# A change to a kernel

A Trainium2 kernel in raw Bass. Each change is traced through the code before it is run; then its result is given, and at the end why.

## The inputs

From the reference program:

~~~python
kernel_name = 'mk_metaformer_d1_conv_nhwc256_r4_9af472'
~~~

The reference program's inputs, by name, type and shape:

~~~text
x: float32 [2, 32, 32, 64]
L0_conv_W_prep: float32 [64, 1280]
L0_conv_b_prep: float32 [1280]
L0_conv_intrinsic: float32 [8, 15, 15, 65]
L0_conv_W_fin: float32 [256, 64]
L0_conv_b_fin: float32 [64]
L0_ffn_Wr: float32 [64, 8]
L0_ffn_br: float32 [8]
L0_ffn_ln_g: float32 [8, 64]
L0_ffn_ln_b: float32 [8, 64]
L0_ffn_W1: float32 [8, 64, 256]
L0_ffn_b1: float32 [8, 256]
L0_ffn_W2: float32 [8, 256, 64]
L0_ffn_b2: float32 [8, 64]
~~~

## The kernel

This version passes the check below. Parts that the changes do not touch are left out, as marked.

~~~python
import math
from contextlib import ExitStack
import concourse.bass as bass
from concourse import mybir
F32 = mybir.dt.float32
F32R = mybir.dt.float32r
I32 = mybir.dt.int32
BF16 = mybir.dt.bfloat16
ALU = mybir.AluOpType
ACT = mybir.ActivationFunctionType
AX = mybir.AxisListType
P = 128
C = 64
NH, HD = 8, 32
WH = 8
WT = WH * WH
NW = 32
NPAIR = NW // 2
NG = NPAIR // 4
TOK = NW * WT
SIDE = 2 * WH - 1
NREL = SIDE * SIDE
NE, HID = 8, 256
EPS_C, EPS_T, EPS_S = 1e-6, 1e-5, 1e-5
QN, Q, K_, KM, V = range(5)
LAG = 16
SLOT = 8
# ... lines 28 to 41 left out
    plan += [(("v", 0), 6, 1), (("v", 1), 7, 1), (("score", 0), 0, 1), (("score", 1), 1, 1)]
    plan += [(("s", tile), 2 + tile % 4, 1) for tile in range(16)]
    for step in range(LAG + NG * 4 + 2):
        plan += [(u, b, r) for u, b, r in pe_steps(step)]
    return plan
def at_step(j, lag):
    return 4 * j + lag + (1 if j >= 2 and (7 if j == 2 else 8) <= lag < 16 else 0) \
        - (1 if j == 3 and lag == 5 else 0)
def pe_steps(t):
    s = []
    if t < NPAIR:
        if t % 2 == 0:
            s += [(("score", t), 0, 1), (("score", t + 1), 1, 1)] if t else []
            if t + 2 < NPAIR:
                s += [(("v", t + 2), 6, 1), (("v", t + 3), 7, 1)]
    if 1 <= t <= NPAIR:
        s.append((("o", t - 1), 2 + (t - 1) % 2, 1))
    def late(lag, *uses):
        return [((use[0], j) + use[1:], bank, 1) for j in range(NG) if t == at_step(j, lag) for use, bank in uses]
    u = t - LAG
    if u < 0:
        return s + late(5, (("ss",), 4)) + late(9, (("on", 0), 5), (("on", 1), 3)) + late(6, (("st",), 5)) \
            + late(10, (("y",), 4)) + late(13, (("x2",), 6)) + late(14, (("lg",), 7))
    if u < 4 * NG:
        s += [(("h", 4 * u + k), k, 1) for k in range(4)]
    s += late(9, (("on", 0), 6))
    if 1 <= u <= 4 * NG:
        s.append((("e", u - 1), 4 + (u - 1) % 2, 1))
    return s + late(9, (("on", 1), 7)) + late(13, (("x2",), 6)) + late(14, (("lg",), 6 if t == at_step(1, 14) else 7)) \
        + late(10, (("y",), 6)) + late(5, (("ss",), 6)) + late(6, (("st",), 7)) + late(16, (("gt",), 7)) \
        + late(LAG + 5, (("out",), 7))
def metaformer_kernel(nc, x, W_prep, b_prep, rel, rel0, W_fin, b_fin, Wr, br, ln_g, ln_b, W1, b1,
                      W2, b2, out):
    before, at_fill, at_drain = {}, {}, {}
    fills, drains = [0] * 8, [0] * 8
    open_part = {}
# ... lines 78 to 83 left out
        before[use] = (bank, open_part.pop(bank, drains[bank]))
# ... lines 85 to 87 left out
    with ExitStack() as ctx:
        sem = lambda name: ctx.enter_context(nc.semaphore(name))
        bank_filled = [sem(f"bank{b}_filled") for b in range(8)]
        bank_drained = [sem(f"bank{b}_drained") for b in range(8)]
        PS = [ctx.enter_context(nc.psum_tensor(f"PS{b}", [P, 512], F32)) for b in range(8)]
        def filled(*use):
            return bank_filled[at_fill[use][0]], at_fill[use][1]
        def drained(*use):
            return bank_drained[at_drain[use][0]], at_drain[use][1]
        base = 16640
        arena = ctx.enter_context(nc.sbuf_tensor("arena", [P, (229344 - base - 512) // 4], F32))
        cursor = [base]
        def sb(name, shape, dt=F32, at=None):
            size = 2 if dt == BF16 else 4
            for n in shape[1:]:
                size *= n
            size = -(-size // 32) * 32
            where = at if at is not None else cursor
            t = nc.alloc_sbuf_tensor_at(name, shape, dt, offset=where[0])
            where[0] += size
            return t
        XR = sb("XR", [P, NPAIR, C])
        W2s = sb("W2s", [P, 16, C])
        XF = sb("XF", [P, NW, WT])
        XC = sb("XC", [P, TOK])
        WV = sb("WV", [P, 256])
        WF = sb("WF", [P, 2, C])
        W1E = sb("W1E", [P, 4 * HID])
        IDN = sb("IDN", [P, P])
        CEN = sb("CEN", [P, P])
        BFB = sb("BFB", [P, C])
        ONES2 = sb("ONES2", [P, 32])
        TRI = sb("TRI", [P, NE, NE], BF16)
        BP = sb("BP", [P, 10])
# ... lines 122 to 124 left out
        LNG = sb("LNG", [P, NE])
        LNB = sb("LNB", [P, NE])
        BRB = sb("BRB", [P, NE])
        WRs = sb("WRs", [P, NE])
        WRR = sb("WRR", [P, 2, NE], F32R)
        MV = sb("MV", [P, NPAIR, 2])
        RZ = sb("RZ", [P, 3, NG, 4])
        NHALF = sb("NHALF", [P, 32])
        BNS = sb("BNS", [P, 4, 6])
        S2 = sb("S2", [P, 2])
        SEL = sb("SEL", [P, 2, P])
# ... lines 136 to 138 left out
        SCN = sb("SCN", [P, NPAIR, 2, 4, WT])
        sq_at = [cursor[0]]
        SQ = sb("SQ", [P, NPAIR, 512])
        y_at = [cursor[0]]
        Y = sb("Y", [P, SLOT, 8, P])
        late = [cursor[0]]
        TMG = sb("TMG", [P, 16, 512])
        WS = sb("WS", [C, 1024], at=sq_at)
        WT_ = sb("WT_", [P, 4, 2, 2, C], at=sq_at)
        REL = sb("REL", [P, 2, 2, NREL], at=sq_at)
        RB = sb("RB", [P, NREL], at=sq_at)
        TAM = sb("TAM", [P, SLOT, SIDE, SIDE], at=sq_at)
        BPS = sb("BPS", [P, SLOT], at=sq_at)
        VE = sb("VE", [P, NPAIR], at=sq_at)
        RS = sb("RS", [P, NPAIR], at=sq_at)
        RA = sb("RA", [P, NPAIR], at=sq_at)
        BNX = sb("BNX", [P, NPAIR, 6], at=sq_at)
        WARM = sb("WARM", [P, 1], at=sq_at)
        RN = nc.alloc_sbuf_tensor_at("RN", [P, 4], F32, offset=rn_at)
        NB = sb("NB", [P, NPAIR], at=sq_at)
        AT = sb("AT", [P, SLOT, C], at=sq_at)
        XM = sb("XM", [P, NW], at=sq_at)
        HOP = [sb(f"HOP{n}", [P, 512], at=sq_at) for n in range(2)]
        assert sq_at[0] <= y_at[0]
        GB = nc.alloc_sbuf_tensor_at("GB", [P, 2, 4, 512], F32, offset=scn_at[0])
        OR = sb("OR", [P, 8, 4, 2, HD + 1], at=late)
        ON = sb("ON", [P, 4, 2, 4, HD], at=late)
        ONT = sb("ONT", [P, 4, 2, P], at=late)
        VA = sb("VA", [P, 4, 4, 2], at=late)
        VB = sb("VB", [P, 4, 4, 2], at=late)
        RSC = sb("RSC", [P, 4, 4, 2], at=late)
        PX = sb("PX", [P, 4, NE], at=late)
        M1 = sb("M1", [P, 4], at=late)
        AR = sb("AR", [P, 4, NE], at=late)
        PG = [sb(f"PG{n}", [P, NE, 4], at=late) for n in range(2)]
        SR = [sb(f"SR{n}", [P, 512], at=late) for n in range(3)]
        SSB = sb("SSB", [P, 512], at=late)
        LG = sb("LG", [P, 4, NE], at=late)
        PR = sb("PR", [P, 4, NE], at=late)
        Z2 = sb("Z2", [P, 4, 2, C], at=late)
        CG = sb("CG", [P, 4, NE, NE], at=late)
        CE = sb("CE", [P, 4, NE, NE], BF16, at=late)
        cursor[0] = max(cursor[0], late[0])
        BV = [sb(f"BV{n}", [P, 2, 4, 2, HD + 1]) for n in range(4)]
        early, w_at = [cursor[0]], [cursor[0]]
        XN = sb("XN", [P, NPAIR, 2, C], at=early)
        TAN = sb("TAN", [P, SLOT, SIDE, SIDE], at=early)
        TNT = TMG
# ... lines 187 to 191 left out
        HR = [sb(f"HR{n}", [P, 512], at=y_at) for n in range(8)]
        GT = [sb(f"GT{n}", [4 * NE, P], at=y_at) for n in range(2)]
        AC = [sb(f"AC{n}", [P, 512], at=y_at) for n in range(2)]
        GM = sb("GM", [P, 512], at=y_at)
        gates = nc.dram_tensor("gates", [NG, 4, 2, 512], F32).ap()
        moved = nc.dram_tensor("moved", [2, WT * NW, 256], F32).ap()
# ... lines 198 to 201 left out
        lnb_in = sem("lnb_in")
        b1_in = sem("b1_in")
        reln_in = sem("reln_in")
        relm_in = sem("relm_in")
        rel0_in = sem("rel0_in")
        small_in = sem("small_in")
        moved_out = [sem(f"moved_out{half}") for half in range(2)]
        hop_added = sem("hop_added")
        moved_in = sem("moved_in")
        w1r_in = sem("w1r_in")
        result_out = sem("result_out")
        dve_step = sem("dve_step")
        pool_step = sem("pool_step")
# ... lines 215 to 228 left out
        on_ready = sem("on_ready")
        rsc_ready = sem("rsc_ready")
# ... lines 231 to 242 left out
        sqp_ready = sem("sqp_ready")
        w1h_ready = sem("w1h_ready")
        w1l_ready = sem("w1l_ready")
        gate_done = sem("gate_done")
        xb_ready = sem("xb_ready")
        N_SMALL = 9
        N_MOVED = 16 * 16
        def twice(x):
            return x.unsqueeze(1).to_broadcast([P, 2, C])
        block = ctx.enter_context(nc.Block())
        @block.sync
        def _(sp):
            for j in range(2):
                sp.dma_start(XR[:, 4 * j:4 * j + 4, :], x[:, 4 * j:4 * j + 4, :]).then_inc(x_in[j], 16)
            sp.dma_start(WS[:, :], W_prep[:, 0:V * 256]).then_inc(wprep_in, 16)
            sp.dma_start(REL[:, 1, :, :], rel[:, 1, :, :]).then_inc(relm_in, 16)
            sp.dma_start(REL[:, 0, :, :], rel[:, 0, :, :]).then_inc(reln_in, 16)
            for r in range(2):
                sp.dma_start(WV[C * r:C * r + C, :], W_prep[:, V * 256:]).then_inc(wv_in, 16)
            for r in range(2):
                sp.dma_start(W1E[C * r:C * r + C, :].rearrange("p (e h) -> p e h", e=4),
                             W1[:, 4 * r:4 * r + 4, :]).then_inc(w1e_in, 16)
            sp.dma_start(B1[:, :], b1).then_inc(b1_in, 16)
            for dst, src in ((B2[:, :], b2), (LNG[0:C, :], ln_g), (LNG[C:P, :], ln_g),
                             (BFB[:, :], b_fin.partition_broadcast(P)),
                             (BRB[:, :], br.partition_broadcast(P)), (WRs[0:C, :], Wr), (WRs[C:P, :], Wr),
                             (WF[:, :, :], W_fin), (W2s[:, :, :], W2)):
                sp.dma_start(dst, src).then_inc(small_in, 16)
            for d in range(2):
                sp.dma_start(W1R[d * C:d * C + C, :, :], W1).then_inc(w1r_in, 16)
            for tile in range(16):
                sp.wait_ge(*drained("m", tile))
                sp.dma_start(moved.rearrange("g n f -> n g f")[P * tile:P * tile + P, :, :],
                             TMG[:, tile, :].rearrange("p (g f) -> p g f", g=2)).then_inc(moved_out[tile // 8], 16)
            rows = moved.rearrange("g (i w) f -> (g i) w f", w=NW)
            for half in range(2):
                sp.wait_ge(moved_out[half], 16 * 8)
                for k in range(4):
                    for g in range(2):
                        lo = C * g + HD * half
                        sp.dma_start(SCN[lo:lo + HD, 4 * k:4 * k + 4, :, :, :].rearrange("p t b h o -> p (t b h o)"),
                                     rows[lo:lo + HD, 8 * k:8 * k + 8, :].rearrange("p w f -> p (w f)")).then_inc(moved_in, 16)
            def send_gates(j):
                sp.wait_ge(*drained("gt", j))
                if j >= 2:
                    sp.wait_ge(*drained("e", 4 * j - 5))
                sp.dma_start(gates[j].rearrange("a d (q n) -> (a d q) n", q=4), GT[j % 2][:, :]).then_inc(gt_out, 16)
                sp.wait_ge(gt_out, 16 * (j + 1))
                for ep in range(4):
                    if j:
                        sp.wait_ge(gates_in[ep], 32 * j)
                    for d in range(2):
                        sp.dma_start(GB[C * d:C * d + C, j % 2, ep, :],
                                     gates[j, ep, d].partition_broadcast(C)).then_inc(gates_in[ep], 16)
            def send_result(j):
                sp.wait_ge(*drained("out", j))
                sp.dma_start(out[:, 4 * j:4 * j + 4, :], XR[:, 4 * j:4 * j + 4, :]).then_inc(result_out, 16)
            send_gates(0)
            for j in range(1, NG):
                send_gates(j)
                send_result(j - 1)
            send_result(NG - 1)
            sp.wait_ge(result_out, 16 * NG)
        HOPS = (1, 4, 7, 10)
        @block.gpsimd
        def _(pool):
            n = [0]
            def step(ins):
                n[0] += 1
                ins.then_inc(pool_step, 1)
                pool.wait_ge(pool_step, n[0])
# ... lines 314 to 316 left out
            G = nc.gpsimd
# ... lines 318 to 320 left out
            step(pool.memset(CEN[C:P, C:P], -1.0 / WT))
            pool.tensor_tensor(CEN[:, :], CEN[:, :], IDN[:, :], ALU.add).then_inc(consts_ready, 1)
            pool.wait_ge(bp_in, 16)
            G.tensor_scalar(BPS[:, :], BP[:, 0:SLOT], 1.0 / C, None, ALU.mult).then_inc(bps_ready, 1)
            step(pool.memset(NHALF[:, :], -0.5))
            step(G.tensor_tensor(S2[:, :], IDN[:, 0:2], IDN[:, HD:HD + 2], ALU.add))
            for h in range(2, 4):
                step(G.tensor_tensor(S2[:, :], S2[:, :], IDN[:, HD * h:HD * h + 2], ALU.add))
            G.tensor_scalar(SEL[:, :, :], S2[:, :].unsqueeze(2).to_broadcast([P, 2, P]), 1.0 / C, None,
                            ALU.mult).then_inc(sel_ready, 1)
            for part, cols in enumerate((slice(0, 8), slice(8, NPAIR))):
                pool.wait_ge(mvx_ready, part + 1)
# ... lines 333 to 406 left out
            def begin(*use):
                bank, count = before[use]
                if count:
                    pe.wait_ge(bank_drained[bank], count)
                return PS[bank]
            def end(ins, *use):
                ins.then_inc(bank_filled[at_fill[use][0]], 1)
            def shift_bias():
                for r in range(2):
                    begin("b1", r)
                for e in range(4):
                    for c in range(2):
                        for r in range(2):
                            rows = slice(C * r, C * r + C)
                            m = nc.tensor.matmul(PS[4 + r][:, 2 * e + c:2 * e + c + 1],
                                                 W1E[rows, e * HID + c * P:e * HID + c * P + P],
                                                 LNB[rows, 4 * r + e:4 * r + e + 1], start=True, stop=True)
                            if (e, c) == (3, 1):
                                end(m, "b1", r)
            def weights():
                begin("wt")
                weight_bias(6, SLOT)
                warm(7)
                pe.wait_ge(wprep_in, 16)
                weight_products(6, SLOT).then_inc(km_ready, 1)
            def weight_bias(lo, hi):
                nc.tensor.matmul(PS[6][:, C * lo:C * hi], IDN[:, :], BPS[:, lo:hi].unsqueeze(2).to_broadcast([P, hi - lo, C]),
                                 start=True, stop=False)
            def weight_products(lo, hi):
                ps = PS[6]
                for n_ in range(lo, hi):
                    m = nc.tensor.matmul(ps[:, n_ * C:n_ * C + C], WS[:, n_ * P:n_ * P + P], CEN[0:C, 0:C],
                                         start=False, stop=(n_ in (5, 7)))
                return m
            def warm(times):
                for _ in range(times):
                    nc.tensor.matmul(PS[7][:, 0:P], IDN[:, :], IDN[:, :], start=True, stop=True)
# ... lines 444 to 461 left out
            def products():
                for g in range(2):
                    for h in range(4):
                        rows = slice(HD * h, HD * h + HD)
                        ps = begin("a", h) if g == 0 else PS[4 + h]
                        m = nc.tensor.matmul(ps[:, g * C:g * C + C], WT_[rows, Q, g, :, :].rearrange("p d c -> p (d c)"),
                                             WT_[rows, K_, g, 0, :], start=True, stop=True)
                        if g == 1:
                            end(m, "a", h)
# ... lines 471 to 497 left out
            def turned(tile):
                pe.wait_ge(*drained("n", tile))
                ps = begin("s", tile)
                for h in range(4):
                    m = nc.tensor.transpose(ps[:, h * P:h * P + P], TNT[:, tile, h * P:h * P + P], IDN[:, :])
                end(m, "s", tile)
            def values(t):
                for a in range(2):
                    begin("v", t + a)
                for b in range(2):
                    for g in range(2):
                        for a in range(2):
                            rows = slice(C * a, C * a + C)
                            lo = (2 * (t + a) + b) * WT
                            m = nc.tensor.matmul(PS[6 + a][C * g:C * g + C, b * P:b * P + P], XC[rows, lo:lo + WT],
                                                 WV[rows, g * P:g * P + P], start=True, stop=True)
                            if b + g == 2:
                                end(m, "v", t + a)
# ... lines 516 to 584 left out
            def weighted(t):
                pe.wait_ge(*drained("score", t))
                pe.wait_ge(*drained("v", t))
                ps = begin("o", t)
                for h in range(4):
                    for b in range(2):
                        dst = ps[b * C:b * C + C, h * 66:h * 66 + 66]
                        m = nc.tensor.matmul(dst, SR[t % 3][:, (2 * h + b) * C:(2 * h + b) * C + C],
                                             BV[t % 4][:, b, h, :, :].rearrange("p g d -> p (g d)"),
                                             start=True, stop=True)
                end(m, "o", t)
            def squares(j):
                pe.wait_ge(sq_ready, 2 * j + 2)
                pe.wait_ge(sqp_ready, 2 * j + 2)
                ps = begin("ss", j)
                for q in range(4):
                    m = nc.tensor.matmul(ps[32 * q:32 * q + 32, :], ONES2[:, :], SQ[:, 4 * j + q, :],
                                         start=True, stop=True)
                end(m, "ss", j)
            def hidden(n):
                u, r = divmod(n, 4)
                j, ep = divmod(u, 4)
                c, d = divmod(r, 2)
                col = (2 * ep + d) * HID + c * P
                ps = begin("h", n)
                nc.tensor.matmul(ps[:, :], W1H[:, col:col + P], X2[:, j * 512:j * 512 + 512], start=True, stop=False)
                end(nc.tensor.matmul(ps[:, :], W1L[:, col:col + P], X2[:, j * 512:j * 512 + 512],
                                     start=False, stop=True), "h", n)
            def down(u):
                ep = u % 4
                ps = begin("e", u)
                for c in range(2):
                    pe.wait_ge(*drained("h", 4 * u + 2 * c))
                    pe.wait_ge(*drained("h", 4 * u + 2 * c + 1))
                    for d in range(2):
                        m = nc.tensor.matmul(ps[d * C:d * C + C, :], W2s[:, 2 * (2 * ep + d) + c, :],
                                             HR[(4 * u + 2 * c + d) % 8][:, :], start=(c == 0), stop=(c == 1),
                                             skip_group_check=True)
                end(m, "e", u)
# ... lines 624 to 716 left out
        def copy_table(engine, copy, kind, h):
            engine.wait_ge(*filled(kind, h))
            bank = before[(kind, h)][0]
            src = PS[bank][:, 0:2 * NREL].rearrange("p (g r) -> p g r", g=2)
            if kind == "tn":
                src = src[:, :, ::-1]
            if kind == "tn":
                dst = TAN[:, 2 * h:2 * h + 2, :, :].rearrange("p g y x -> p g (y x)")
            else:
                dst = TAM[:, :, :, :].rearrange("p (g h) y x -> p g h (y x)", g=2)[:, :, h, :]
            copy(dst, src).then_inc(bank_drained[bank], 1)
        def copy_moved(engine, copy, tile):
            b = before[("m", tile)][0]
            engine.wait_ge(*filled("m", tile))
            copy(TMG[:, tile, :], PS[b][:, :]).then_inc(bank_drained[b], 1)
        def store_turn(engine, copy, tile):
            b = before[("n", tile)][0]
            engine.wait_ge(*filled("n", tile))
            copy(TNT[:, tile, :], PS[b][:, :]).then_inc(bank_drained[b], 1)
        def store_keys(engine, copy, n):
            part, slot = divmod(n, SLOT)
            bank = before[("yk", n)][0]
            engine.wait_ge(*filled("yk", n))
            copy(Y[:, slot, 4 * part:4 * part + 4, :].rearrange("p k o -> p (k o)"), PS[bank][:, :])\
                .then_inc(bank_drained[bank], 1)
        @block.scalar
        def _(act):
            A = nc.scalar.activation
# ... lines 745 to 754 left out
            def act_copy(dst, src):
                return A(dst, src, ACT.Copy)
            act.wait_ge(km_ready, 1)
            def weight_copies(lo, hi):
                for d in range(2):
                    last = A(WT_[:, lo:hi, :, d, :], PS[6][:, P * lo:P * hi].rearrange("p (k g c) -> p k g c", g=2, c=C),
                             ACT.Copy)
                return last
            weight_copies(KM, KM + 1).then_inc(wt_ready, 1)
            def normalised(part, qs):
                act.wait_ge(rx_ready, part)
                for q in qs:
                    last = A(XN[:, q, :, :], twice(XR[:, q, :]), ACT.Identity, scale=RS[:, q:q + 1], bias=NB[:, q:q + 1])
                last.then_inc(xn2_ready, 1)
# ... lines 769 to 772 left out
            for j in (1, 0):
                b = before[("xt", j)][0]
                act.wait_ge(*filled("xt", j))
                A(XF[:, 8 * j:8 * j + 8, :].rearrange("p w o -> p (w o)"), PS[b][:, :], ACT.Copy,
                  bias=1.0).then_inc(bank_drained[b], 1)
            act.wait_ge(*filled("wt"))
            weight_copies(QN, KM).then_inc(bank_drained[6], 1)
            for tile in range(0, 16, 2):
                copy_moved(act, act_copy, tile)
# ... lines 782 to 784 left out
                if tile == 8:
                    for h in range(4):
                        act.wait_ge(*filled("a", h))
                        A(AT[:, :, :].rearrange("p (g h) c -> p g h c", g=2)[:, :, h, :],
                          PS[4 + h][:, 0:P].rearrange("p (g c) -> p g c", g=2),
                          ACT.Copy).then_inc(bank_drained[4 + h], 1)
            act.wait_ge(small_in, 16 * N_SMALL)
            A(WRR[:, 0, :], WRs[:, :], ACT.Copy).then_inc(wrh_ready, 1)
            def high_weights(e):
                A(W1H[:, e * HID:e * HID + HID], W1R[:, e, :], ACT.Copy,
                  scale=LNG[:, e:e + 1]).then_inc(w1h_ready, 1)
            act.wait_ge(w1r_in, 32)
            for j in (2, 3):
                act.wait_ge(*filled("xt", j))
            for m in range(8):
                store_keys(act, act_copy, 2 * m)
                if m % 2:
                    high_weights(m // 2)
            for half in range(2):
                act.wait_ge(moved_out[half], 16 * 8)
            for m in range(8):
                store_turn(act, act_copy, 2 * m)
                if m % 2:
                    high_weights(4 + m // 2)
            def value_copies(tv):
                if tv < 4:
                    act.wait_ge(bv_zeroed, tv + 1)
                else:
                    act.wait_ge(*filled("o", tv - 4))
                b = 6 + tv % 2
                act.wait_ge(*filled("v", tv))
                for g in range(2):
                    last = A(BV[tv % 4][g * C:g * C + C, :, :, g, 0:HD].rearrange("p b h d -> p (b h) d"),
                             PS[b][g * C:g * C + C, 0:256].rearrange("p (n d) -> p n d", d=HD), ACT.Copy)
                last.then_inc(bank_drained[b], 1)
            value_copies(0)
            value_copies(1)
            for k in range(4):
# ... lines 823 to 825 left out
                act.wait_ge(*filled("s", HOPS[k]))
                A(HOP[k % 2][:, :], PS[b][:, :], ACT.Copy).then_inc(bank_drained[b], 1)
            def hidden_act(n):
                u, r = divmod(n, 4)
                ep = u % 4
                c, d = divmod(r, 2)
                col = 2 * (2 * ep + d) + c
                act.wait_ge(*filled("h", n))
                if n >= 8:
                    act.wait_ge(*filled("e", u - 2))
                b = n % 4
                A(HR[n % 8][:, :], PS[b][:, :], ACT.Gelu, bias=B1P[:, col:col + 1]).then_inc(bank_drained[b], 1)
            def high_half(t):
                for j in range(NG):
                    if t == at_step(j, 13):
                        act.wait_ge(*filled("x2", j))
                        b = before[("x2", j)][0]
                        A(X2[:, 512 * j:512 * j + 512], PS[b][:, :], ACT.Copy).then_inc(x2hi_ready, 1)
            def output_transposed(t):
                for j in range(NG):
                    if t != at_step(j, 9):
                        continue
                    for half in range(2):
                        act.wait_ge(*filled("on", j, half))
                        b = before[("on", j, half)][0]
                        if half == 0 and j >= 1:
                            act.wait_ge(*filled("y", j - 1))
                        A(ONT[:, 2 * half:2 * half + 2, :, :].rearrange("p q g o -> p (q g o)"), PS[b][:, :],
                          ACT.Copy).then_inc(bank_drained[b], 1)
            def sums_copied(j):
                if j >= 1:
                    act.wait_ge(*filled("st", j - 1))
                act.wait_ge(*filled("ss", j))
                b = before[("ss", j)][0]
                A(SSB[:, :], PS[b][:, :], ACT.Copy).then_inc(bank_drained[b], 1)
            def tokens_normalised(j):
                act.wait_ge(rz_ready, 2 * j + 1)
                for q in range(4):
                    last = A(Z2[:, q, :, :], twice(XR[:, 4 * j + q, :]), ACT.Identity, scale=RZ[:, 0, j, q:q + 1],
                             bias=RN[:, q:q + 1])
                last.then_inc(z2_ready, 1)
            def router_tanh(j):
                act.wait_ge(arg_ready, j + 1)
                A(PX[:, :, :], AR[:, :, :], ACT.Tanh).then_inc(tanh_ready, 1)
            for t in range(LAG + 4 * NG + 1):
# ... lines 871 to 873 left out
                if 1 <= t <= NPAIR:
                    a = t - 1
                    if a >= 8:
                        act.wait_ge(on_ready, a - 7)
                    act.wait_ge(*filled("o", a))
                    A(OR[:, a % 8, :, :, :].rearrange("p h w d -> p (h w d)"), PS[2 + a % 2][:, 0:264],
                      ACT.Copy).then_inc(bank_drained[2 + a % 2], 1)
                if t in (5, 9, 13):
                    sums_copied((t - 5) // 4)
                if t < LAG:
                    output_transposed(t)
                    high_half(t)
                if t < NPAIR and t % 2 == 0:
                    act.wait_ge(*drained("score", t))
                    A(SQ[:, t, :], SR[t % 3][:, :], ACT.Square).then_inc(sq_ready, 1)
                u = t - LAG
                if 0 <= u < 4 * NG:
                    if u == 0:
                        act.wait_ge(*filled("score", NPAIR - 1))
                        act.wait_ge(*drained("b1", 0))
                        act.wait_ge(*drained("b1", 1))
# ... lines 895 to 906 left out
        def _(dve):
            n = [0]
            def step(ins):
                n[0] += 1
                ins.then_inc(dve_step, 1)
                dve.wait_ge(dve_step, n[0])
            V_ = nc.vector
            def moments(xin, j):
                for q in range(4):
                    last = V_.bn_stats(BNS[:, q, :], xin[:, q, :])
                step(last)
                for q in range(4):
                    last = V_.bn_aggr(MV[:, 4 * j + q, :], BNS[:, q, :])
                return last
# ... lines 921 to 929 left out
            def normalised(part, qs):
                dve.wait_ge(rs_ready, part)
                for q in qs:
                    last = V_.scalar_tensor_tensor(out=XN[:, q, :, :], in0=twice(XR[:, q, :]), scalar=MV[:, q, 0:1],
                                                   in1=RS[:, q:q + 1].unsqueeze(2).to_broadcast([P, 2, C]),
                                                   op0=ALU.subtract, op1=ALU.mult)
                last.then_inc(xn_ready, 1)
# ... lines 937 to 941 left out
            for j in (3, 2):
                b = before[("xt", j)][0]
                dve.wait_ge(*filled("xt", j))
                V_.tensor_scalar(XF[:, 8 * j:8 * j + 8, :].rearrange("p w o -> p (w o)"), PS[b][:, :], 1.0, None,
                                 ALU.add).then_inc(bank_drained[b], 1)
            def window_sums(j):
                dve.wait_ge(*drained("xt", j))
                V_.tensor_reduce(XM[:, 8 * j:8 * j + 8], XF[:, 8 * j:8 * j + 8, :], AX.X, ALU.add).then_inc(xm_ready, 1)
            for tile in range(1, 16, 2):
                copy_moved(dve, V_.tensor_copy, tile)
# ... lines 952 to 955 left out
            def low_weights(e):
                dve.wait_ge(w1h_ready, e + 1)
                cols = slice(e * HID, e * HID + HID)
                V_.scalar_tensor_tensor(out=W1L[:, cols], in0=W1R[:, e, :], scalar=LNG[:, e:e + 1],
                                        in1=W1H[:, cols].bitcast(F32), op0=ALU.mult,
                                        op1=ALU.subtract).then_inc(w1l_ready, 1)
# ... lines 962 to 964 left out
                    low_weights(m // 2 - 1)
            dve.wait_ge(b1_in, 16)
            for r in range(2):
                dve.wait_ge(*filled("b1", r))
                V_.tensor_tensor(B1P[:, 8 * r:8 * r + 8], PS[4 + r][:, 0:8], B1[:, 8 * r:8 * r + 8],
                                 ALU.add).then_inc(bank_drained[4 + r], 1)
            for half in range(2):
                dve.wait_ge(moved_out[half], 16 * 8)
            for m in range(8):
                store_turn(dve, V_.tensor_copy, 2 * m + 1)
                if m % 2 == 0:
                    low_weights(3 + m // 2)
            low_weights(7)
            dve.wait_ge(moved_in, N_MOVED)
            for tile in range(16):
                if tile in HOPS:
# ... lines 981 to 984 left out
                V_.tensor_tensor(part, PS[b][:, :].rearrange("p (h u w) -> p w h u", h=4, u=4), part,
                                 ALU.add).then_inc(bank_drained[b], 1)
            dve.wait_ge(*drained("s", 12))
            dve.wait_ge(*drained("s", 13))
            dve.wait_ge(*drained("s", 14))
            dve.wait_ge(*drained("s", 15))
            dve.wait_ge(hop_added, 4)
            def inverse_root(y, v, work):
                guess = 0x5F3759DF + 0.5 * math.log2(WT - 1) * 2.0 ** 23
                step(V_.tensor_scalar(y.bitcast(I32), v.bitcast(I32), -0.5, guess, ALU.mult, ALU.add))
                for n_ in range(3):
                    step(V_.scalar_tensor_tensor(out=work, in0=y, scalar=-0.5 / (WT - 1), in1=y, op0=ALU.mult,
                                                 op1=ALU.mult))
                    step(V_.tensor_tensor(work, work, v, ALU.mult))
                    last = V_.scalar_tensor_tensor(out=y, in0=work, scalar=1.5, in1=y, op0=ALU.add, op1=ALU.mult)
                    if n_ < 2:
                        step(last)
                return last
            def score_variance(t):
                for j in range(NG):
                    if t != at_step(j, 7):
                        continue
                    q0 = (4 * j) % 8
                    flat = lambda m: m[:, :, :, :].rearrange("p q h g -> p (q h g)")
                    dve.wait_ge(*drained("o", 4 * j + 3))
                    sums = OR[:, q0:q0 + 4, :, :, HD].rearrange("p q h w -> p q (h w)")
                    step(V_.scalar_tensor_tensor(out=VA[:, :, :, :].rearrange("p q h w -> p q (h w)"), in0=sums,
                                                 scalar=-1.0 / WT, in1=sums, op0=ALU.mult, op1=ALU.mult))
                    dve.wait_ge(*filled("st", j))
                    b = before[("st", j)][0]
                    ss = PS[b][:, :].rearrange("p (h q r) -> p q h r", h=4, q=4)[:, :, :, 0:2]
                    V_.tensor_tensor(VB[:, :, :, :], ss, VA[:, :, :, :], ALU.add).then_inc(bank_drained[b], 1)
                    dve.wait_ge(*drained("st", j))
                    step(V_.tensor_scalar(flat(VB), flat(VB), 0.0, EPS_S * (WT - 1), ALU.max, ALU.add))
                    if j >= 1:
                        dve.wait_ge(on_ready, 4 * j)
                    inverse_root(flat(RSC), flat(VB), flat(VA)).then_inc(rsc_ready, 1)
                    dve.wait_ge(rsc_ready, j + 1)
            def logits(j):
                dve.wait_ge(*filled("lg", j))
                b = before[("lg", j)][0]
                parts = PS[b][:, 0:64].rearrange("p (q k e) -> p q k e", q=4, k=2)
                step(V_.tensor_copy(LG[:, :, :], parts[:, :, 0, :]))
                V_.tensor_tensor(LG[:, :, :], LG[:, :, :], parts[:, :, 1, :], ALU.add)\
                    .then_inc(bank_drained[b], 1)
                dve.wait_ge(*drained("lg", j))
                dve.wait_ge(rz_ready, 2 * j + 2)
                step(V_.tensor_tensor(LG[:, :, :], LG[:, :, :],
                                      RZ[:, 2, j, :].unsqueeze(2).to_broadcast([P, 4, NE]), ALU.mult))
                step(V_.tensor_tensor(LG[:, :, :], LG[:, :, :],
                                      BRB[:, :].unsqueeze(1).to_broadcast([P, 4, NE]), ALU.add))
                step(V_.tensor_reduce(M1[:, :], LG[:, :, :], AX.X, ALU.max))
                step(V_.tensor_tensor(LG[:, :, :], LG[:, :, :], M1[:, :].unsqueeze(2).to_broadcast([P, 4, NE]),
                                      ALU.subtract))
            def router(j):
                other = LG[:, :, :].unsqueeze(2).to_broadcast([P, 4, NE, NE])
                own = LG[:, :, :].unsqueeze(3).to_broadcast([P, 4, NE, NE])
                flat = lambda m: m[:, :, :, :].rearrange("p q e f -> p q (e f)")
                step(V_.tensor_tensor(CG[:, :, :, :], other, own, ALU.subtract))
                step(V_.scalar_tensor_tensor(out=flat(CE), in0=flat(CG), scalar=0.0,
                                             in1=TRI[:, :, :].rearrange("p e f -> p (e f)").unsqueeze(1)
                                             .to_broadcast([P, 4, NE * NE]),
                                             op0=ALU.is_equal, op1=ALU.mult))
                step(V_.scalar_tensor_tensor(out=flat(CG), in0=flat(CG), scalar=0.0, in1=flat(CE),
                                             op0=ALU.is_gt, op1=ALU.add))
                step(V_.tensor_reduce(PR[:, :, :], CG[:, :, :, :], AX.X, ALU.add))
                step(V_.tensor_scalar(PR[:, :, :], PR[:, :, :], 1.5, 0.5, ALU.is_lt, ALU.mult))
                step(V_.tensor_tensor(AR[:, :, :], PR[:, :, :], LG[:, :, :], ALU.mult))
                step(V_.tensor_reduce(M1[:, :], AR[:, :, :], AX.X, ALU.add))
                V_.tensor_tensor(AR[:, :, :], LG[:, :, :], M1[:, :].unsqueeze(2).to_broadcast([P, 4, NE]),
                                 ALU.subtract).then_inc(arg_ready, 1)
            def gate(u):
# ... lines 1057 to 1065 left out
                V_.scalar_tensor_tensor(out=dst[:, :], in0=PS[b][:, :], scalar=B2[:, ep:ep + 1],
                                        in1=GB[:, j % 2, ep, :], op0=ALU.add, op1=ALU.mult).then_inc(bank_drained[b], 1)
                if ep and u < 4 * NG - 1:
                    dve.wait_ge(*drained("e", u))
                    V_.tensor_tensor(AC[j % 2][:, :], AC[j % 2][:, :], GM[:, :], ALU.add).then_inc(gate_done, 1)
            def gate_pair(j):
                dve.wait_ge(tanh_ready, j + 1)
                if j >= 2:
                    dve.wait_ge(*filled("gt", j - 2))
                    dve.wait_ge(gt_out, 16 * (j - 1))
                V_.scalar_tensor_tensor(out=PG[j % 2][:, :, :].rearrange("p e q -> p q e"), in0=PX[:, :, :],
                                        scalar=1.0, in1=PR[:, :, :], op0=ALU.add, op1=ALU.mult).then_inc(gates_ready, 1)
            def gates_turned(j):
                b = before[("gt", j)][0]
                dve.wait_ge(*filled("gt", j))
                V_.tensor_copy(GT[j % 2][:, :], PS[b][0:4 * NE, 0:P]).then_inc(bank_drained[b], 1)
            def residual(j):
                x1 = XR[:, 4 * j:4 * j + 4, :]
                dve.wait_ge(*filled("y", j))
                b = before[("y", j)][0]
                V_.tensor_tensor(x1, PS[b][:, 0:256].rearrange("p (q c) -> p q c", q=4), x1,
                                 ALU.add).then_inc(bank_drained[b], 1)
                dve.wait_ge(*drained("y", j))
                moments(x1, j).then_inc(mv_ready, 1)
            def tokens_normalised(j):
                dve.wait_ge(rz_ready, 2 * j + 1)
                if j >= 1:
                    dve.wait_ge(*filled("x2", j - 1))
                for q in range(4):
                    n_ = 4 * j + q
                    last = V_.scalar_tensor_tensor(out=Z2[:, q, :, :], in0=twice(XR[:, n_, :]), scalar=MV[:, n_, 0:1],
                                                   in1=RZ[:, 0, j, q:q + 1].unsqueeze(2).to_broadcast([P, 2, C]),
                                                   op0=ALU.subtract, op1=ALU.mult)
                last.then_inc(z2_ready, 1)
            def low_half(j):
                dve.wait_ge(x2hi_ready, j + 1)
                lo = X2[C:P, 512 * j:512 * j + 512]
                b = before[("x2", j)][0]
                V_.tensor_tensor(lo, PS[b][C:P, :], lo.bitcast(F32), ALU.subtract).then_inc(bank_drained[b], 1)
            def result(j):
                y = XR[:, 4 * j:4 * j + 4, :]
                dve.wait_ge(*filled("out", j))
                b = before[("out", j)][0]
                parts = PS[b][:, :].rearrange("p (q d c) -> p q d c", q=4, d=2)
                step(V_.tensor_tensor(y, parts[:, :, 0, :], y, ALU.add))
                V_.tensor_tensor(y, parts[:, :, 1, :], y, ALU.add).then_inc(bank_drained[b], 1)
            for t in range(LAG + 4 * NG + 6):
                u = t - LAG - 2
# ... lines 1114 to 1118 left out
                for tv in (t, t + 1) if t < NPAIR and t % 2 == 0 else ():
                    if tv >= 3:
                        dve.wait_ge(*filled("o", tv - 3))
                        dve.wait_ge(sqp_ready if tv % 2 == 0 else sq_ready, (tv - 3) // 2 + 1)
                    dve.wait_ge(*filled("score", tv))
                    V_.tensor_tensor(SR[tv % 3][:, :].rearrange("p (h b o) -> p h b o", h=4, b=2),
                                     PS[tv % 2][:, :].rearrange("p (h b o) -> p h b o", h=4, b=2),
                                     SCN[:, tv, :, :, :].rearrange("p b h o -> p h b o"),
                                     ALU.add).then_inc(bank_drained[tv % 2], 1)
                for j in range(NG):
                    if t == 4 * j + LAG:
                        gate_pair(j)
                for j in range(NG):
                    if t == at_step(j, 13):
                        low_half(j)
                    if t == at_step(j, 11):
                        residual(j)
                    if j and t == at_step(j, 12):
                        tokens_normalised(j)
                for j in range(NG):
                    if t == at_step(j, 14):
                        logits(j)
                        if j >= 2:
                            router(j)
                    if j < 2 and t == 4 * j + 15:
                        router(j)
                for j in range(NG):
                    if t == 4 * j + LAG:
                        gates_turned(j)
                score_variance(t)
def kernel(**inputs):
    import numpy as np
    import concourse.bacc as bacc
    from concourse.bass_utils import run_bass_kernel_spmd
    a = {k: np.asarray(v) for k, v in inputs.items()}
    rel = a["L0_conv_intrinsic"].reshape(2, 4, NREL, 1 + 2 * HD)
    arrays = {
        "x": a["x"].reshape(2, 4, WH, 2, 2, WH, C).transpose(4, 2, 5, 0, 1, 3, 6).reshape(P, NPAIR, C),
        "W_prep": a["L0_conv_W_prep"],
        "b_prep": a["L0_conv_b_prep"].reshape(10, P).T,
        "rel": rel[..., 1:].reshape(2, 4, NREL, 2, HD).transpose(1, 4, 3, 0, 2).reshape(P, 2, 2, NREL),
        "rel0": rel[..., 0].reshape(NH, NREL),
        "W_fin": a["L0_conv_W_fin"].reshape(2, P, C).transpose(1, 0, 2),
        "b_fin": a["L0_conv_b_fin"],
        "Wr": a["L0_ffn_Wr"],
        "br": a["L0_ffn_br"],
        "ln_g": a["L0_ffn_ln_g"].T,
        "ln_b": a["L0_ffn_ln_b"].T,
        "W1": a["L0_ffn_W1"].transpose(1, 0, 2),
        "b1": a["L0_ffn_b1"].reshape(2 * NE, P).T,
        "W2": a["L0_ffn_W2"].reshape(2 * NE, P, C).transpose(1, 0, 2),
        "b2": a["L0_ffn_b2"].reshape(4, P).T,
    }
    arrays = {k: np.ascontiguousarray(v) for k, v in arrays.items()}
    nc = bacc.Bacc("TRN2", target_bir_lowering=False, num_devices=1)
    args = [nc.dram_tensor(f"in_{k}", v.shape, mybir.dt.from_np(v.dtype), kind="ExternalInput").ap()
            for k, v in arrays.items()]
    out = nc.dram_tensor("out", (P, NPAIR, C), F32, kind="ExternalOutput").ap()
    metaformer_kernel(nc, *args, out)
    r = run_bass_kernel_spmd(nc, [{f"in_{k}": v for k, v in arrays.items()}], core_ids=[0])
    y = np.asarray(r.results[0]["out"]).reshape(2, WH, WH, 2, 4, 2, C)
    return np.ascontiguousarray(y.transpose(3, 4, 1, 5, 0, 2, 6).reshape(2, 32, 32, C))
~~~

## The check

Each version is built for the chip and then run in the instruction-level simulator with its race detector on. The run must end, and the outputs must be finite and agree with the reference within bounds. A version can fail by a data race, a semaphore race, a deadlock, NaN or inf, wrong values, a read of memory that it has not written, or a refusal by the build. The simulator fills memory that was never written with NaN and refuses most reads of bytes that still belong to an earlier tile.

## Change 1, to the kernel above

~~~diff
--- before.py
+++ after.py
@@ -45,8 +45,11 @@
         plan += [(u, b, r) for u, b, r in pe_steps(step)]
     return plan
 def at_step(j, lag):
-    return 4 * j + lag + (1 if j >= 2 and (7 if j == 2 else 8) <= lag < 16 else 0) \
-        - (1 if j == 3 and lag == 5 else 0)
+    if j < 2 or lag >= 16:
+        return 4 * j + lag
+    if j == 2:
+        return 8 + lag + (0 if lag < 6 else 2 if lag < 8 else 1)
+    return 12 + lag + (0 if lag < 8 else 1)
 def pe_steps(t):
     s = []
     if t < NPAIR:
@@ -60,15 +63,15 @@
         return [((use[0], j) + use[1:], bank, 1) for j in range(NG) if t == at_step(j, lag) for use, bank in uses]
     u = t - LAG
     if u < 0:
-        return s + late(5, (("ss",), 4)) + late(9, (("on", 0), 5), (("on", 1), 3)) + late(6, (("st",), 5)) \
-            + late(10, (("y",), 4)) + late(13, (("x2",), 6)) + late(14, (("lg",), 7))
+        return s + late(4, (("ss",), 4)) + late(5, (("st",), 5)) + late(9, (("on", 0), 4), (("on", 1), 3)) \
+            + late(14, (("lg",), 7)) + late(10, (("y",), 4)) + late(13, (("x2",), 6))
     if u < 4 * NG:
         s += [(("h", 4 * u + k), k, 1) for k in range(4)]
     s += late(9, (("on", 0), 6))
     if 1 <= u <= 4 * NG:
         s.append((("e", u - 1), 4 + (u - 1) % 2, 1))
     return s + late(9, (("on", 1), 7)) + late(13, (("x2",), 6)) + late(14, (("lg",), 6 if t == at_step(1, 14) else 7)) \
-        + late(10, (("y",), 6)) + late(5, (("ss",), 6)) + late(6, (("st",), 7)) + late(16, (("gt",), 7)) \
+        + late(10, (("y",), 6)) + late(4, (("ss",), 6)) + late(5, (("st",), 7)) + late(16, (("gt",), 7)) \
         + late(LAG + 5, (("out",), 7))
 def metaformer_kernel(nc, x, W_prep, b_prep, rel, rel0, W_fin, b_fin, Wr, br, ln_g, ln_b, W1, b1,
                       W2, b2, out):
@@ -205,7 +208,7 @@
         relm_in = sem("relm_in")
         rel0_in = sem("rel0_in")
         small_in = sem("small_in")
-        moved_out = [sem(f"moved_out{half}") for half in range(2)]
+        moved_out = sem("moved_out")
         hop_added = sem("hop_added")
         moved_in = sem("moved_in")
         w1r_in = sem("w1r_in")
@@ -246,7 +249,7 @@
         gate_done = sem("gate_done")
         xb_ready = sem("xb_ready")
         N_SMALL = 9
-        N_MOVED = 16 * 16
+        N_MOVED = 16 * 8
         def twice(x):
             return x.unsqueeze(1).to_broadcast([P, 2, C])
         block = ctx.enter_context(nc.Block())
@@ -273,15 +276,12 @@
             for tile in range(16):
                 sp.wait_ge(*drained("m", tile))
                 sp.dma_start(moved.rearrange("g n f -> n g f")[P * tile:P * tile + P, :, :],
-                             TMG[:, tile, :].rearrange("p (g f) -> p g f", g=2)).then_inc(moved_out[tile // 8], 16)
+                             TMG[:, tile, :].rearrange("p (g f) -> p g f", g=2)).then_inc(moved_out, 16)
             rows = moved.rearrange("g (i w) f -> (g i) w f", w=NW)
-            for half in range(2):
-                sp.wait_ge(moved_out[half], 16 * 8)
-                for k in range(4):
-                    for g in range(2):
-                        lo = C * g + HD * half
-                        sp.dma_start(SCN[lo:lo + HD, 4 * k:4 * k + 4, :, :, :].rearrange("p t b h o -> p (t b h o)"),
-                                     rows[lo:lo + HD, 8 * k:8 * k + 8, :].rearrange("p w f -> p (w f)")).then_inc(moved_in, 16)
+            sp.wait_ge(moved_out, 16 * 16)
+            for k in range(NPAIR // 2):
+                sp.dma_start(SCN[:, 2 * k:2 * k + 2, :, :, :].rearrange("p t b h o -> p (t b h o)"),
+                             rows[:, 4 * k:4 * k + 4, :].rearrange("p w f -> p (w f)")).then_inc(moved_in, 16)
             def send_gates(j):
                 sp.wait_ge(*drained("gt", j))
                 if j >= 2:
@@ -800,8 +800,7 @@
                 store_keys(act, act_copy, 2 * m)
                 if m % 2:
                     high_weights(m // 2)
-            for half in range(2):
-                act.wait_ge(moved_out[half], 16 * 8)
+            act.wait_ge(moved_out, 16 * 16)
             for m in range(8):
                 store_turn(act, act_copy, 2 * m)
                 if m % 2:
@@ -878,8 +877,8 @@
                     act.wait_ge(*filled("o", a))
                     A(OR[:, a % 8, :, :, :].rearrange("p h w d -> p (h w d)"), PS[2 + a % 2][:, 0:264],
                       ACT.Copy).then_inc(bank_drained[2 + a % 2], 1)
-                if t in (5, 9, 13):
-                    sums_copied((t - 5) // 4)
+                if t in (4, 8, 12):
+                    sums_copied((t - 4) // 4)
                 if t < LAG:
                     output_transposed(t)
                     high_half(t)
@@ -968,8 +967,7 @@
                 dve.wait_ge(*filled("b1", r))
                 V_.tensor_tensor(B1P[:, 8 * r:8 * r + 8], PS[4 + r][:, 0:8], B1[:, 8 * r:8 * r + 8],
                                  ALU.add).then_inc(bank_drained[4 + r], 1)
-            for half in range(2):
-                dve.wait_ge(moved_out[half], 16 * 8)
+            dve.wait_ge(moved_out, 16 * 16)
             for m in range(8):
                 store_turn(dve, V_.tensor_copy, 2 * m + 1)
                 if m % 2 == 0:
@@ -989,37 +987,36 @@
             dve.wait_ge(*drained("s", 14))
             dve.wait_ge(*drained("s", 15))
             dve.wait_ge(hop_added, 4)
-            def inverse_root(y, v, work):
+            flat = lambda m: m[:, :, :, :].rearrange("p q h g -> p (q h g)")
+            def newton(n_):
+                y, v, work = flat(RSC), flat(VB), flat(VA)
+                step(V_.scalar_tensor_tensor(out=work, in0=y, scalar=-0.5 / (WT - 1), in1=y, op0=ALU.mult, op1=ALU.mult))
+                step(V_.tensor_tensor(work, work, v, ALU.mult))
+                last = V_.scalar_tensor_tensor(out=y, in0=work, scalar=1.5, in1=y, op0=ALU.add, op1=ALU.mult)
+                if n_ < 2:
+                    step(last)
+                return last
+            def score_variance(j):
+                q0 = (4 * j) % 8
+                dve.wait_ge(*drained("o", 4 * j + 3))
+                sums = OR[:, q0:q0 + 4, :, :, HD].rearrange("p q h w -> p q (h w)")
+                step(V_.scalar_tensor_tensor(out=VA[:, :, :, :].rearrange("p q h w -> p q (h w)"), in0=sums,
+                                             scalar=-1.0 / WT, in1=sums, op0=ALU.mult, op1=ALU.mult))
+                dve.wait_ge(*filled("st", j))
+                b = before[("st", j)][0]
+                ss = PS[b][:, :].rearrange("p (h q r) -> p q h r", h=4, q=4)[:, :, :, 0:2]
+                V_.tensor_tensor(VB[:, :, :, :], ss, VA[:, :, :, :], ALU.add).then_inc(bank_drained[b], 1)
+                dve.wait_ge(*drained("st", j))
+                step(V_.tensor_scalar(flat(VB), flat(VB), 0.0, EPS_S * (WT - 1), ALU.max, ALU.add))
+                if j >= 1:
+                    dve.wait_ge(on_ready, 4 * j)
                 guess = 0x5F3759DF + 0.5 * math.log2(WT - 1) * 2.0 ** 23
-                step(V_.tensor_scalar(y.bitcast(I32), v.bitcast(I32), -0.5, guess, ALU.mult, ALU.add))
-                for n_ in range(3):
-                    step(V_.scalar_tensor_tensor(out=work, in0=y, scalar=-0.5 / (WT - 1), in1=y, op0=ALU.mult,
-                                                 op1=ALU.mult))
-                    step(V_.tensor_tensor(work, work, v, ALU.mult))
-                    last = V_.scalar_tensor_tensor(out=y, in0=work, scalar=1.5, in1=y, op0=ALU.add, op1=ALU.mult)
-                    if n_ < 2:
-                        step(last)
-                return last
-            def score_variance(t):
-                for j in range(NG):
-                    if t != at_step(j, 7):
-                        continue
-                    q0 = (4 * j) % 8
-                    flat = lambda m: m[:, :, :, :].rearrange("p q h g -> p (q h g)")
-                    dve.wait_ge(*drained("o", 4 * j + 3))
-                    sums = OR[:, q0:q0 + 4, :, :, HD].rearrange("p q h w -> p q (h w)")
-                    step(V_.scalar_tensor_tensor(out=VA[:, :, :, :].rearrange("p q h w -> p q (h w)"), in0=sums,
-                                                 scalar=-1.0 / WT, in1=sums, op0=ALU.mult, op1=ALU.mult))
-                    dve.wait_ge(*filled("st", j))
-                    b = before[("st", j)][0]
-                    ss = PS[b][:, :].rearrange("p (h q r) -> p q h r", h=4, q=4)[:, :, :, 0:2]
-                    V_.tensor_tensor(VB[:, :, :, :], ss, VA[:, :, :, :], ALU.add).then_inc(bank_drained[b], 1)
-                    dve.wait_ge(*drained("st", j))
-                    step(V_.tensor_scalar(flat(VB), flat(VB), 0.0, EPS_S * (WT - 1), ALU.max, ALU.add))
-                    if j >= 1:
-                        dve.wait_ge(on_ready, 4 * j)
-                    inverse_root(flat(RSC), flat(VB), flat(VA)).then_inc(rsc_ready, 1)
-                    dve.wait_ge(rsc_ready, j + 1)
+                step(V_.tensor_scalar(flat(RSC).bitcast(I32), flat(VB).bitcast(I32), -0.5, guess, ALU.mult, ALU.add))
+                newton(0)
+            def score_roots(j):
+                newton(1)
+                newton(2).then_inc(rsc_ready, 1)
+                dve.wait_ge(rsc_ready, j + 1)
             def logits(j):
                 dve.wait_ge(*filled("lg", j))
                 b = before[("lg", j)][0]
@@ -1128,11 +1125,18 @@
                 for j in range(NG):
                     if t == 4 * j + LAG:
                         gate_pair(j)
+                for j in range(2):
+                    if t == at_step(j, 15):
+                        router(j)
+                for j in range(NG):
+                    if t == at_step(j, 11):
+                        residual(j)
+                for j in range(NG):
+                    if t == at_step(j, 7):
+                        score_roots(j)
                 for j in range(NG):
                     if t == at_step(j, 13):
                         low_half(j)
-                    if t == at_step(j, 11):
-                        residual(j)
                     if j and t == at_step(j, 12):
                         tokens_normalised(j)
                 for j in range(NG):
@@ -1140,12 +1144,12 @@
                         logits(j)
                         if j >= 2:
                             router(j)
-                    if j < 2 and t == 4 * j + 15:
-                        router(j)
                 for j in range(NG):
                     if t == 4 * j + LAG:
                         gates_turned(j)
-                score_variance(t)
+                for j in range(NG):
+                    if t == at_step(j, 6):
+                        score_variance(j)
 def kernel(**inputs):
     import numpy as np
     import concourse.bacc as bacc
~~~

### Trace

1. The hunks, in order.
 - `at_step` is rewritten. It drives bank plan and engine loops.
 - `pe_steps`, early branch: `ss` at lag 4 (bank 4), `st` at lag 5 (bank 5), `on 0` moves from bank 5 to bank 4, and `lg` is listed before `y` and `x2`.
 - `pe_steps`, later branch: `ss` at 4 (bank 6), `st` at 5 (bank 7).
 - `moved_out` becomes one semaphore, and `N_MOVED` becomes 16*8.
 - SP: one wait of 256, then eight DMAs into SCN on 128 partitions.
 - ACT and DVE: one wait on `moved_out` at 256.
 - ACT: `sums_copied` at t = 4, 8, 12.
 - DVE: `inverse_root` is split into `newton`, `score_variance` and `score_roots`; buffers VA, VB, RSC.
 - DVE loop: order of router, residual, score_roots, low_half, tokens_normalised and score_variance.

2. `at_step` by hand. Old: j=0,1 gives 4j+lag. Old j=2 adds 1 for lags 7..15; old j=3 adds 1 for 8..15 and takes 1 at lag 5. New j=2: lag 4→12, 5→13, 6→16, 7→17, 9→18, 10→19, 11→20, 13→22, 14→23, 15→24. New j=3: 4→16, 5→17, 6→18, 7→19, 9→22, 10→23, 11→24, 13→26, 14→27. Lags of 16 and more are unchanged. For j=3, `ss` falls at 16, whereas ACT's literal `(4, 8, 12)` covers only j=0,1,2. Old j=3 `ss` at lag 5 was 16, also outside `(5, 9, 13)`, so that copy sits in the left-out lines at t=16. The new value 16 agrees with the old one, and this count is consistent.

3. Do PE's own call sites follow? PE's step loop is in lines 624 to 716, left out, and the diff does not touch them. If PE used `at_step(j, 5)` literally for `squares`, it would issue `ss` at the old lag while the plan expects lag 4. The printed `pe_steps` builds a list of uses, and PE may dispatch from that list; the reorder of `lg` in the list suggests that order there is executed order. The deciding lines are left out.

4. Is the PE order in a step legal, with the list as issue order? At t=14 the early list has `lg 0` (lag 14), `y 1` (lag 10). At t=13: `st 2` (13), `on 1` (lag 9, t=13), `x2 0` (13). At t=9: `st 1` (9), then `on 0 of j=0`. At t=5: of the late uses, `st 0` alone. Bank 4 uses by t: `ss 0` at 4, `ss 1` at 8, `on 0 j=0` at 9, `y 0` at 10, `ss 2` at 12, `on 0 j=1` at 13, `y 1` at 14. Bank 5: `st` at 5, 9, 13. Each bank is reused after the drain count held in `before`.

5. Do those drains arrive without a cycle? `ss 1` in bank 4 at t=8 is drained by ACT `sums_copied(1)` at ACT t=8, which waits `filled st 0` (PE t=5). `on 0` for j=0 at t=9 needs that drain. `y 0` at t=10 needs `on 0` drained by ACT `output_transposed` at t=9. `ss 2` at t=12 needs `y 0` drained by DVE residual(0) at DVE t=11. `on 0` j=1 at t=13 needs `ss 2` drained by ACT t=12, which waits `filled st 1` (t=9). `y 1` at 14 follows. No wait points forward.

6. Does `squares(j)` at lag 4 have its inputs? It waits `sq_ready` ≥ 2j+2 and `sqp_ready` ≥ 2j+2. ACT squares even t, after `sums_copied` in the same step: group 0 needs t=0 and t=2, done before ACT t=4. GpSimd handles odd t: 1 and 3. DVE adds scores tv=t,t+1 at even t, so score 2 and 3 are added at t=2. Group 1 needs 4..7, added by t=6. ACT at t=4 waits `filled ss 0`, which needs squares 0 and 2, done earlier, and Pool's squares of 1 and 3, whose producers are DVE adds at t=0,2. DVE's add of tv=3 waits `filled o 0`, which PE issues at t=1. No dependence reaches ACT t=4.

7. DVE adds at t=4: tv=4 waits `filled o 1` and tv=5 waits `filled o 2`. PE issues `o 2` at t=3, before `ss 0` at t=4, so PE is not blocked ahead of it. Score bank fills 4 and 5 are listed at t=4 before `ss 0`.

8. `score_variance(0)` is now at DVE t=6, waiting `drained o 3` (ACT t=4) and `filled st 0` (PE t=5). ACT t=4 order: OR copy first, then `sums_copied`. PE's `st 0` at t=5 needs SSB from ACT t=4. Both precede. For j=1 at t=10: `drained o 7` (ACT t=8), `filled st 1` (PE t=9), and `on_ready` ≥ 4. `on_ready` counts normalisations of group 0, consumed by `on 0` at PE t=9; the roots come from `score_roots(0)` at DVE t=7. Before DVE t=10 that is done, so the wait is met.

9. Does splitting the Newton work let VA, VB or RSC be overwritten? `score_variance(0)` t=6, `score_roots(0)` t=7; (1) at 10, 11; (2) at 16, 17; (3) at 18, 19. No two groups overlap, and within one step roots precede variance. `newton(0)` ends with `step(last)`; `newton(1)` likewise; `newton(2)` increments `rsc_ready`, and DVE waits j+1. RSC is rewritten only after `on_ready` ≥ 4j, so its readers have finished. The guess is written into RSC through a `step`. Arithmetic is unchanged: three iterations in all.

10. Group 3: variance at DVE t=18 waits `on_ready` ≥ 12, that is, group 2's normalisation, whose roots come at t=17. `filled st 3`: PE t=17, after `ss 3` at t=16. `ss 3` uses bank 6, `st 3` bank 7. Bank 6 then holds `on 0 j=2` at t=18, `y 2` at 19, `on 0 j=3` at 22 beside `x2 2` at 22, `y 3` at 23, with `lg` in bank 7 at 23. At t=18 `on 0` needs `rsc_ready` 3 from DVE t=17. DVE t=17 order: `score_roots(2)`, then `low_half` 1 (lag 13, j=1, t=17). Bank 6 at t=17 holds `x2 1`, drained by DVE t=17 before `on 0 j=2` at t=18; `lg 1` at t=18 is listed after `on 0`, in bank 6. `lg 1` then is drained by DVE `logits(1)` at t=18, and `y 2` at t=19 follows. But the listed order at t=18 places `on 0`, `e 1`, `on 1`, then `lg`: ACT drains `on 0` at t=18 before `lg 1`. No cycle.

11. DVE t=18: logits(1) comes before variance(3). `lg 1` needs `x2 1` and ACT's `high_half` of t=17, and bank 6 drained of `on 0 j=2`, which needs the ONs made by Pool from `rsc_ready` 3 at DVE t=17. Met. DVE t=16: variance(2) comes after gate_pair(0), gates_turned(0), and waits `st 2` from PE t=13 and `drained o 11` at ACT t=12. Met; `on_ready` ≥ 8 comes from roots(1) at t=11. `gt 0` at t=16 is bank 7, before `st 3` at 17; DVE drains it at t=16 in `gates_turned(0)`, ahead of variance(2).

12. `router` at `at_step(j, 15)` for j<2 gives t=15 and 19, as before. It now precedes residual (old residual first). At t=19, router(1) reads LG from logits(1) at t=18. gate_pair(1) is at t=20. residual(2) at t=20 precedes tokens_normalised(2) at t=21. At t=15, residual(1) follows router(0). LG, AR, PR are read by router before the next logits at t=18; PX by gate_pair(0) at t=16 reads PR from router(0). logits(2) with router(2) run at t=23 and gate_pair(1) was at t=20; logits(3) with router(3) at t=27 follows gate_pair(2) at t=24. PR order holds.

13. `moved_out`: sixteen DMAs, each +16, total 256, and every wait is for 256. Since the full sum is awaited, no partial count can satisfy it; the Trainium skill warns against a threshold that later DMAs' early increments can meet, and 256 is the whole stream. Leftover waits on `moved_out[half]` in an unseen line would break, but all printed uses changed.

14. SCN loads: `range(NPAIR // 2)` is k=0..7, each `[128, 2*512]`; source `rows[:, 4k:4k+4, :]` is 4*256=1024 values. `rows` has (2*64)=128 rows of w=32, so w reaches 32 at k=7. Eight DMAs on `moved_in`: 128 = 16*8 = `N_MOVED`. DVE waits for all. The old form covered the same elements: k=0..3, 8 w's for 4 t's. Mapping per t is equal. HOP and TNT: `store_turn` overwrites TMG only after 256, so DMA reads of TMG have landed. The SCN scores address may alias GB, but GB is written later by `send_gates`, after drained `gt 0`, at t=16 or later; GB covers SCN's first 16 KiB (t=0..7), read by DVE at t≤6. Unchanged.

15. XR and `Z2`: ACT `tokens_normalised(0)` waits `rz_ready`; unaffected. ACT at t=12 `sums_copied(2)` waits `filled ss 2`, PE t=12, which needs bank 4 drained of `y 0` by DVE t=11 and squares of 8..11. Those adds come at DVE t=8,10, and DVE t=10 variance(1) waits `st 1`, earlier. DVE t=10's add of tv=11 waits `o 8` (PE t=9) and `sq_ready` ≥ 5 (ACT square of t=8, after ACT t=8's `sums_copied(1)`). Met.

16. Weighing: the printed waits form no forward cycle, sums and shapes match, and arithmetic is unchanged. The riskiest new access is `on 0` sharing bank 4 with `ss` and `y`, closed by `pe.wait_ge(bank_drained[bank], count)` in `begin`. The residual risk is in left-out PE, ACT and Pool lines that must follow the new lags. The forecast is a pass.

Verdict before the run: it passes the check (chance of passing: 77 in 100).

### Result

The version deadlocked.

~~~text
DeadlockException: Deadlock detected!
simulate(): machine quiescent with 22 timeline(s) still parked — deadlock:
  core 0 I-1552: parked on SemWait { wait: SyncWait { sync_type: semaphore, id: 115, ant_name: Some("bank7_drained"), wait_mode: sem_ge_imm, wait_value: Some(18), wait_reg: None }, receive_overhead_ns: 29 }
  core 0 I-218: parked on SemWait { wait: SyncWait { sync_type: semaphore, id: 115, ant_name: Some("bank7_drained"), wait_mode: sem_ge_imm, wait_value: Some(20), wait_reg: None }, receive_overhead_ns: 0 }
  core 0 I-2266: parked on SemWait { wait: SyncWait { sync_type: semaphore, id: 107, ant_name: Some("bank7_filled"), wait_mode: sem_ge_imm, wait_value: Some(19), wait_reg: None }, receive_overhead_ns: 8 }
  core 0 I-2826: parked on SemWait { wait: SyncWait { sync_type: semaphore, id: 106, ant_name: Some("bank6_filled"), wait_mode: sem_ge_imm, wait_value: Some(20), wait_reg: None }, receive_overhead_ns: 7 }
[cut]
~~~

## Trying a fix

The cut message parks PE (I-1552) on `bank7_drained` 18, ACT (I-2266) on `bank7_filled` 19, DVE (I-2826) on `bank6_filled` 20 and SP (I-218) on `bank7_drained` 20. Which engine owns each is likely, read from the order of the blocks. In `pe_steps`, bank 7 runs `gt 0` (t=16), `st 3` (17), `on 1` of group 2 (18), `gt 1` (20): 17 to 20. Bank 6's fill 20 is `lg 1`. `on 1` needs `st 3` drained, which `score_variance(3)` does at DVE t=18, but after `logits(1)`. That waits for `lg 1`, planned behind `on 1`. Moving `st` to lag 5 put `st 3` ahead of `on 1`; it used to follow at t=18. One repair is to drain `st 3` before DVE waits for `lg 1`. Moving the DVE call keeps the new lags and banks.

~~~diff
--- before.py
+++ after.py
@@ -1140,4 +1140,6 @@
                     if j and t == at_step(j, 12):
                         tokens_normalised(j)
+                    if t == at_step(j, 6):
+                        score_variance(j)
                 for j in range(NG):
                     if t == at_step(j, 14):
@@ -1148,7 +1150,4 @@
                     if t == 4 * j + LAG:
                         gates_turned(j)
-                for j in range(NG):
-                    if t == at_step(j, 6):
-                        score_variance(j)
 def kernel(**inputs):
     import numpy as np
~~~

At t=18 `score_variance(3)` now drains `st 3` before `logits(1)`, so `on 1` and then `lg 1` can issue. Its `on_ready` wait of 12 counts group 2, whose roots DVE finished at t=17. At t=16 `score_variance(2)` moves ahead of `gates_turned(0)`, but waits only for `st 2` and older work. Counts and space stay as they are. Bank uses after t=18 fall on their old steps; unseen Pool lines or a later race remain the risk. Chance of passing: 85 in 100.

The patched version passed the check.

The pass confirms that draining `st 3` ahead of `logits(1)` clears the deadlock. The patch cures the fault in the simulator (the patched version was not run on a chip) and keeps the change's lags, banks and transfers. What it gives up is that `score_variance(2)` now precedes `gates_turned(0)` at t=16. The assignment of instructions to engines was read from block order, and the Pool lines behind `on_ready` stay unseen. PE's step loop and the first part of the bank plan are left out too, so PE's order was read from `pe_steps`, and the numbers 17 to 20 were fitted to the message.

## Why change 1 failed

The deciding rule comes from the code: each engine stops at its wait until the count arrives, so a drain placed behind a wait on work that itself needs the drain is never reached. Before the change, `st 3` stood behind `on 1` and `lg 1` in the list of step 18, so neither needed its drain. A chip would hang too, since the Trainium skill's page on hangs names unsatisfiable semaphore waits as a cause; not run there.

The trace in hindsight. Step 11 went wrong. It noted that "logits(1) comes before variance(3)" at DVE step 18, then closed with "Met" after checking only the inputs of `lg 1` and its own bank 6. It did not ask which bank-7 use stands ahead of `lg 1` in PE's list and needs the drain of `st 3`.

Step 10 had listed `on 0`, `e 1`, `on 1`, then `lg` for step 18, but checked only bank 6 there and ended "No cycle". Step 16's claim of no forward cycle falls with it. Step 5 traced the drains of bank 4 before step 16, and no step followed bank 7 from `st 3` to `on 1`.

To carry over. When a change moves a PSUM bank's fill or its drain against other work, find the bank's next user and check that the draining engine reaches the drain before any wait on work queued behind that user.
